# A change to a kernel

A Trainium2 kernel in raw Bass. Each change is traced through the code before it is run; then its result is given, and at the end why.

## The inputs

The reference program's inputs, by name, type and shape:

~~~text
L0_attn_x: float32 [2, 1024, 128]
L0_attn_w_dw: float32 [128, 3]
L0_attn_w_pw: float32 [128, 128]
L0_attn_w_qkv: float32 [384, 128]
L0_attn_w_o: float32 [128, 128]
L0_attn_w_gate: float32 [128, 128]
L0_attn_b_gate: float32 [128]
L0_attn_ln_g: float32 [128]
L0_attn_ln_b: float32 [128]
L0_attn_w_moe_gate: float32 [4, 128]
L0_attn_w1: float32 [4, 512, 128]
L0_attn_b1: float32 [4, 512]
L0_attn_w2: float32 [4, 128, 512]
L0_attn_b2: float32 [4, 128]
L0_ffn_wg: float32 [128, 8]
L0_ffn_w_gate: float32 [8, 128, 512]
L0_ffn_w_down: float32 [8, 512, 128]
L0_c: float32 [2, 128]
L0_wmod: float32 [128, 768]
~~~

## The kernel

This version passes the check below. Parts that the changes do not touch are left out, as marked.

~~~python
from contextlib import ExitStack
import concourse.bass as bass
from concourse import mybir
F32 = mybir.dt.float32
F32R = mybir.dt.float32r
BF16 = mybir.dt.bfloat16
U32 = mybir.dt.uint32
ALU = mybir.AluOpType
ACT = mybir.ActivationFunctionType
AX = mybir.AxisListType
P = 128
BATCH, SEQ, D = 2, 1024, 128
TOKENS = BATCH * SEQ
TILES = TOKENS // P
BT = 4
NBLK = TILES // BT
W = BT * P
TPB = SEQ // P
BPB = SEQ // W
HEADS = 16
DH = D // HEADS
M1 = DH + 1
CH = M1 * D
NH9 = M1 * HEADS
E1 = 4
FC = 4
E2 = 8
CAP = 2 * TOKENS // E2
SLOTS = E2 * CAP
ROW = D + 3
LINE1 = TOKENS + CAP
LINE2 = TOKENS
LN_EPS = 1e-5
DEN_EPS = 1e-6
BIG = 3.0e38
MOD = 6
S_DW, S_BG, S_LG, S_LB, S_MG, S_B1, S_WG, S_C = 0, 3, 4, 5, 6, 10, 26, 34
N_SMALL = 36
C_ID, C_TRI, C_BD, C_COS, C_SIN, C_REV, C_TOK, C_SLOT, C_TRASH = 0, 128, 256, 400, 464, 528, 536, 552, 556
N_CONST = C_TRASH + E2 * BT
def block_kernel(nc, x, small, proj, wmod, w1, w2, b2, w_up, w_down, const, cmask, out):
    with ExitStack() as ctx:
        def sb(name, shape, dt=F32):
            return ctx.enter_context(nc.sbuf_tensor(name, shape, dt))
        def sem(name):
            return ctx.enter_context(nc.semaphore(name))
        line1 = nc.dram_tensor("line1", (E2 * LINE1, ROW), F32).ap()
        line2 = nc.dram_tensor("line2", (E2 * LINE2, ROW), F32).ap()
        chosen = nc.dram_tensor("chosen", (2 * TOKENS + SLOTS, D), F32).ap()
        ps = ctx.enter_context(nc.psum_tensor("ps", [P, 8, 512], F32))
        B_D, B_Q, B_KV, B_M, B_UP, B_DN = 0, 1, 2, 4, (5, 6), 7
        c_sb = sb("c_sb", [P, N_CONST])
        cm_sb = sb("cm_sb", [P, 2, P], BF16)
        s_sb = sb("s_sb", [P, N_SMALL])
        proj_sb = sb("proj_sb", [P, 6 * P])
        ident = c_sb[:, C_ID:C_ID + P]
        tri = c_sb[:, C_TRI:C_TRI + P]
        headmask = c_sb[:, C_BD:C_BD + NH9]
        strict, ones = cm_sb[:, 0, :], cm_sb[:, 1, :]
# ... lines 60 to 113 left out
        lg = sb("lg", [P, BT, E2])
        gt_ = sb("gt_", [P, BT, E2])
        rt = sb("rt", [P, 4, BT, E2])
        rs = sb("rs", [P, 10, BT])
        oh = sb("oh", [P, TILES, 2 * E2])
        ohb = sb("ohb", [P, TILES, 2 * E2], BF16)
        before = sb("before", [P, NBLK, 2 * E2], BF16)
        chose = sb("chose", [P, 2 * E2])
        exps = sb("exps", [P, TILES, 2])
        loc = sb("loc", [P, TILES, 2])
        dest = sb("dest", [P, TILES, 2])
        past = sb("past", [P, BT])
        dest_i = sb("dest_i", [P, TILES, 2], U32)
        count = sb("count", [P, E2])
        count_i = sb("count_i", [P, E2], U32)
        second = sb("second", [P, E2, BT])
        trash = sb("trash", [P, E2, BT])
        addr = sb("addr", [P, 4, BT])
        row_w = sb("row_w", [P, E2, BT])
        back_i = sb("back_i", [P, E2, BT], U32)
        back = wide[:, 0:TILES * 2 * D].rearrange("p (k t d) -> p k t d", t=TILES, k=2)
        def rows(e):
            return phi[:, e % 2].rearrange("p t d -> p (t d)")[:, 0:BT * ROW].rearrange("p (t d) -> p t d", t=BT)
        L = lambda n: [sem(f"{n}_{i}") for i in range(NBLK)]
# ... lines 138 to 158 left out
            sem(n) for n in ("og_ps", "gate_ready", "x2T_ready", "x2_ps", "x2_ready", "xm_ready", "h2T_ps",
                             "h2T_ready", "h2_split"))
        mix_ps, mix_shift, mix_exp, mix_ready, gwT_ps, gwT_ready, b2_ps, acc_ready, x3_ready, h2_high = (
            sem(n) for n in ("mix_ps", "mix_shift", "mix_exp", "mix_ready", "gwT_ps", "gwT_ready", "b2_ps",
                             "acc_ready", "x3_ready", "h2_high"))
        up_ps, hid_ready, down_ps, down_added = (sem(n) for n in ("up_ps", "hid_ready", "down_ps", "down_added"))
        h3_ready, h3T_ps, h3T_ready, route_ps, route_shift, route_exp, onehot_ready, pos_ps, dest_ready = (
            sem(n) for n in ("h3_ready", "h3T_ps", "h3T_ready", "route_ps", "route_shift", "route_exp",
                             "onehot_ready", "pos_ps", "dest_ready"))
        count_ready, scattered = sem("count_ready"), [sem(f"scattered_{k}") for k in range(2)]
        moved = [sem(f"moved_{e}") for e in range(E2)]
        rows_in = [sem(f"rows_in_{e}") for e in range(E2)]
        rowsT_ps, rowsT_hi, rowsT_lo, eup_ps, ehid_ready, edown_ps, eout_ready, back_i_ready = (
            sem(n) for n in ("rowsT_ps", "rowsT_hi", "rowsT_lo", "eup_ps", "ehid_ready", "edown_ps", "eout_ready",
                             "back_i_ready"))
        chosen_written = [sem(f"chosen_written_{i}") for i in range(2)]
        back_in = L("back_in")
        both_ready, comb_ready, stored = sem("both_ready"), sem("comb_ready"), sem("stored")
        LAG = BT + 3
        STEPS = NBLK * E1 + LAG
        LAST = NBLK - 1
        LAST_BANKS = (7, 0, 1, 2)
        def live(blk):
            return 0 <= blk < NBLK
        def qkv_bank(t):
            blk, j = divmod(t, BT)
            return ((B_Q, B_KV, B_KV + 1, B_M), (B_Q, B_UP[0], B_UP[1], B_Q))[min(blk, 1)][j] if blk < 3 else B_Q
        def pw_bank(blk):
            return B_DN if 1 <= blk <= 2 else B_D
        def mix_bank(e):
            return B_KV if e == NBLK * E1 - 1 else B_DN
        def cols(ap, blk, pad):
            o = pad + (blk % BPB) * W
            return ap[:, blk // BPB, o:o + W]
        def wait_phi(engine, t):
            if t == 0:
                engine.wait_ge(phi0_ready, 1)
            else:
                engine.wait_ge(phi_ready, t // BT + 1)
        def up_weights(k):
            return (wuh, wul) if k // E1 == 1 else (w1h, w1l)
        def tiles(ap, blk):
            return ap[:, blk * BT:(blk + 1) * BT]
        def xstage(e):
            return (xh if e % 2 == 0 else xm)[:]
        def gelus(act, e):
            for c in range(FC):
                u = e * FC + c
                act.wait_ge(eup_ps, u + 1)
                if e >= 2 and c == 0:
                    act.wait_ge(edown_ps, e - 1)
                if e < 2 and c == 0:
                    act.wait_ge(down_ps, NBLK * E1)
                nc.scalar.activation(hid[:, e % 2, c, :], ps[:, 2 + c, :], ACT.Gelu).then_inc(ehid_ready, 1)
        block = ctx.enter_context(nc.Block())
        @block.sync
        def _(sp):
# ... lines 216 to 223 left out
            sp.dma_start(proj_sb[:], proj).then_inc(proj_in, 16)
            sp.dma_start(wst[:], w1).then_inc(wst_in[0], 16)
            for b in range(2, NBLK):
                sp.dma_start(tiles(x_sb, b), tiles(xv, b)).then_inc(x_in[b], 16)
            sp.dma_start(w2_sb[:], w2).then_inc(w2_in, 16)
            sp.dma_start(b2_sb[:], b2).then_inc(w2_in, 16)
            sp.dma_start(wd_sb[:], w_down).then_inc(wd_in, 16)
            sp.wait_ge(zero_ready, 1)
            for e in range(E2):
                sp.dma_start(line2[e * LINE2:e * LINE2 + CAP, :].rearrange("(p r) d -> p (r d)", p=P),
                             zero[:, 0:BT * ROW]).then_inc(zeroed, 16)
            cz = chosen[0:2 * TOKENS, :].rearrange("(p r) d -> p (r d)", p=P)
            for i in range(BT):
                sp.dma_start(cz[:, i * 1024:(i + 1) * 1024], zero).then_inc(zeroed, 16)
            for half in range(2):
                sp.wait_ge(w_split, E1 * (half + 1))
                sp.dma_start(wst[:], w_up[:, half * E1:(half + 1) * E1, :]).then_inc(wst_in[1 + half], 16)
            def append(e):
                sp.dma_start(line1[bass.ds(first[e] + e * LINE1, CAP), :],
                             line2[e * LINE2:e * LINE2 + CAP, :]).then_inc(moved[e], 16)
            sp.wait_ge(count_ready, 1)
            first = [sp.value_load(count_i[0:1, e:e + 1], min_val=0, max_val=CAP) for e in range(E2)]
            sp.wait_ge(scattered[1], 16 * TILES)
            append(0)
            append(1)
            sp.wait_ge(scattered[0], 16 * TILES)
            for e in range(E2):
                sp.wait_ge(moved[e], 16)
                if 1 <= e < E2 - 1:
                    append(e + 1)
                if e >= 2:
                    sp.wait_ge(rowsT_ps, e - 1)
                    sp.wait_ge(back_i_ready, e - 1)
                sp.dma_start(rows(e), line1[e * LINE1:e * LINE1 + CAP, :].rearrange("(t p) d -> p t d", p=P)) \
                    .then_inc(rows_in[e], 16)
            cv = chosen[0:2 * TOKENS, :].rearrange("(k t p) d -> p k t d", k=2, p=P)
            for half in chosen_written:
                sp.wait_ge(half, 16 * BT * E2 // 2)
            for b in range(NBLK):
                for k in range(2):
                    sp.dma_start(tiles(back[:, k], b), tiles(cv[:, k], b)).then_inc(back_in[b], 16)
            for b in range(NBLK):
                sp.wait_ge(comb_ready, b + 1)
                sp.dma_start(tiles(ov, b), tiles(x_sb, b)).then_inc(stored, 16)
            sp.wait_ge(stored, 16 * NBLK)
        @block.gpsimd
        def _(pool):
            g = nc.gpsimd
            n = [0]
            def step(ins):
                n[0] += 1
                ins.then_inc(pool_step, 1)
                return n[0]
# ... lines 277 to 283 left out
            last.then_inc(v_ones, 1)
            pool.wait_ge(pool_step, a)
            def inv_std(i, blk):
                pool.wait_ge(var_ready[i], blk + 1)
                a = step(g.tensor_scalar(tiles(ve[i], blk), tiles(mv[i], blk)[:, :, 1], LN_EPS, None, ALU.add))
                if i < 2:
                    a = step(g.tensor_scalar(tiles(shift[i], blk), tiles(mv[i], blk)[:, :, 0], -1.0, None, ALU.mult))
                pool.wait_ge(pool_step, a)
                ins = g.tensor_tensor(tiles(rstd[i], blk), tiles(ve[i], blk), mhalf[:], ALU.pow)
                if i == 2:
                    ins.then_inc(rstd_ready[i], 1)
                    return
                pool.wait_ge(pool_step, step(ins))
                g.tensor_tensor(tiles(shift[i], blk), tiles(shift[i], blk), tiles(rstd[i], blk), ALU.mult) \
                    .then_inc(rstd_ready[i], 1)
            def split(k):
                hi, lo = (w[:, k % E1, :] for w in up_weights(k))
                pool.wait_ge(w_high, k + 1)
                g.tensor_tensor(lo, wst[:, k % E1, :], hi.bitcast(F32), ALU.subtract).then_inc(w_split, 1)
            def difference(blk):
                pool.wait_ge(x1_ready, blk + 1)
                if blk >= 1:
                    pool.wait_ge(og_ps, blk)
                g.tensor_tensor(diff[:], cols(x1T, blk, 1), cols(x1T, blk, 0), ALU.subtract) \
                    .then_inc(diff_ready, 1)
            def residual3(blk):
                pool.wait_ge(down_added, (blk + 1) * E1)
                ga = modb[:, blk // BPB, 0, None, :].broadcast_to([P, BT, D])
                pool.wait_ge(pool_step, step(g.tensor_tensor(acc[:], acc[:], ga, ALU.mult)))
                g.tensor_tensor(tiles(x_sb, blk), acc[:], tiles(x_sb, blk), ALU.add).then_inc(x3_ready, 1)
            def rotate_sum(blk):
                pool.wait_ge(rot_parts, blk)
                a = phi[:, blk % 2]
                g.tensor_tensor(a, a, rot_b[:], ALU.add).then_inc(rot_ready, 1)
            def scatter(k, t):
                g.indirect_dma_start(out=(line1, line2)[k],
                                     out_offset=bass.IndirectOffsetOnAxis(dest_i[:, t, k:k + 1], 0),
                                     in_=h3r[:, t, :], in_offset=None).then_inc(scattered[k], 16)
            def scatters(blk):
                pool.wait_ge(dest_ready, blk + 1)
                for k in (1, 0):
                    for j in range(BT):
                        scatter(k, BT * blk + j)
            inv_std(0, 0)
            inv_std(0, 1)
            for s in range(STEPS):
                b, f = divmod(s, BT)
                if f == 3 and b >= 2 and live(b + 1):
                    rotate_sum(b + 1)
                if f == 2 and live(b - 1):
                    inv_std(1, b - 1)
# ... lines 335 to 353 left out
            for e in range(E2):
                for j in range(BT):
                    pool.wait_ge(eout_ready, BT * e + j + 1)
                    g.indirect_dma_start(out=chosen, out_offset=bass.IndirectOffsetOnAxis(back_i[:, e, j:j + 1], 0),
                                         in_=xstage(e)[:, j, :], in_offset=None).then_inc(chosen_written[e % 2], 16)
            for blk in range(NBLK):
                pool.wait_ge(back_in[blk], 32)
                a, b_ = tiles(back[:, 0], blk), tiles(back[:, 1], blk)
                g.tensor_tensor(a, a, b_, ALU.add).then_inc(both_ready, 1)
        @block.scalar
        def _(act):
# ... lines 365 to 367 left out
            def normalise(i, blk, src, dst, done):
                act.wait_ge(rstd_ready[i], blk + 1)
                for j in range(BT):
                    t = BT * blk + j
                    last = a_.activation(dst[:, j, :], src[:, t, :], ACT.Identity, bias=shift[i][:, t:t + 1],
                                         scale=rstd[i][:, t:t + 1])
                last.then_inc(done, 1)
            def modulation_rows():
                act.wait_ge(mod_ps, 2)
                for b in range(BATCH):
                    last = a_.activation(modb[:, b].rearrange("p m d -> p (m d)"), ps[:, B_UP[b], :], ACT.Copy)
                last.then_inc(modb_ready, 1)
            def high_part(k):
                act.wait_ge(wst_in[k // E1], 16)
                if k == E1:
                    act.wait_ge(zeroed, 16 * (E2 + BT))
                if k == 2 * E1:
                    act.wait_ge(up_ps, NBLK * E1 * FC)
                a_.activation(up_weights(k)[0][:, k % E1, :], wst[:, k % E1, :], ACT.Copy).then_inc(w_high, 1)
            def xhat(blk):
                if blk >= 1:
                    act.wait_ge(hT_ps, blk)
                normalise(0, blk, x_sb, xh, xh_ready)
            def xhat2(blk):
                if blk >= 1:
                    act.wait_ge(h2T_ps, blk)
                normalise(1, blk, x2, xm, xm_ready)
# ... lines 395 to 419 left out
            def phi_exp(blk):
                act.wait_ge(rot_ready, blk + 1)
                if blk >= 1:
                    act.wait_ge(phi_ready, blk)
                a_.activation(rot_b[:], phi[:, blk % 2], ACT.Exp)
                a_.activation(qk[:], phi[:, blk % 2], ACT.Relu).then_inc(exp_ready, 1)
            def qT_evac(t):
                act.wait_ge(qT_ps, t + 1)
                if t >= 2:
                    act.wait_ge(tail_ps, t - 1)
                a_.activation(qT[:, t % 2, :], ps[:, B_Q, 384:512], ACT.Copy).then_inc(qT_ready, 1)
            def attT_evac(t):
                blk, j = t // BT, t % BT
                act.wait_ge(attT_ps, t + 1)
                if j == 0 and blk >= 1:
                    act.wait_ge(x2_ps, blk)
                a_.activation(attT[:, j * P:(j + 1) * P], ps[:, B_Q, 384:512], ACT.Copy).then_inc(attT_ready, 1)
            def gate_evac(blk):
                act.wait_ge(og_ps, blk + 1)
                if blk >= 1:
                    act.wait_ge(x2T_ready, blk)
                a_.activation(gate[:], ps[:, B_Q, :], ACT.Tanh, bias=hbg[:, 0:1], scale=0.5) \
                    .then_inc(gate_ready, 1)
            def x2_evac(blk):
                act.wait_ge(x2_ps, blk + 1)
                a_.activation(tiles(x2, blk), ps[:, B_D, :].rearrange("p (t d) -> p t d", t=BT), ACT.Copy) \
                    .then_inc(x2_ready, 1)
# ... lines 447 to 457 left out
            def mix_exps(blk):
                act.wait_ge(mix_shift, blk + 1)
                a_.activation(sm[:], sm[:], ACT.Exp).then_inc(mix_exp, 1)
            def gwT_evac(blk):
                act.wait_ge(gwT_ps, blk + 1)
                if blk >= 1:
                    act.wait_ge(b2_ps, blk)
                a_.activation(gwT[:], ps[:, B_D, 0:P], ACT.Copy).then_inc(gwT_ready, 1)
            def silu(u):
                e = u // FC
                act.wait_ge(up_ps, u + 1)
                if e >= 2:
                    act.wait_ge(down_ps, e - 1)
                c = S_B1 + u % (E1 * FC)
                a_.activation(hid[:, e % 2, u % FC, :], ps[:, B_UP[u % 2], :], ACT.Silu,
                              bias=s_sb[:, c:c + 1]).then_inc(hid_ready, 1)
            def h3T_evac(blk):
                act.wait_ge(h3T_ps, blk + 1)
                if blk >= 1:
                    act.wait_ge(route_ps, blk)
                a_.activation(h3T[:], ps[:, B_D, :], ACT.Copy).then_inc(h3T_ready, 1)
            def route_exps(blk):
                act.wait_ge(route_shift, blk + 1)
                a_.activation(gt_[:], gt_[:], ACT.Exp).then_inc(route_exp, 1)
# ... lines 482 to 499 left out
                def silus(c0):
                    if 0 <= e < NBLK * E1:
                        for c in range(c0, c0 + 2):
                            silu(e * FC + c)
                def query(s):
                    if s < TILES:
                        qT_evac(s)
                def attended(s):
                    if 1 <= s <= TILES:
                        attT_evac(s - 1)
# ... lines 510 to 576 left out
        def _(dve):
            v = nc.vector
            n = [0]
            def step(ins):
                n[0] += 1
                ins.then_inc(dve_step, 1)
                return n[0]
            def after(k=None):
                dve.wait_ge(dve_step, n[0] if k is None else k)
            v.memset(hT[:, :, 0:2], 0.0).then_inc(pads_ready, 1)
            statistics = []
            def stats(i, blk, src):
                if statistics:
                    dve.wait_ge(*statistics[-1])
                statistics.append((var_ready[i], blk + 1))
                for j in range(BT):
                    step(v.bn_stats(st[:, j, :], src[:, j, :]))
                after()
                for j in range(BT):
                    last = v.bn_aggr(tiles(mv[i], blk)[:, j, :], st[:, j, :])
                last.then_inc(var_ready[i], 1)
            def modulation():
                dve.wait_ge(sc_ready, 1)
                v.tensor_copy(scb[:], scT[:, :, None].broadcast_to([P, 2, P])).then_inc(scb_ready, 1)
                v.tensor_scalar(hbg[:], s_sb[:, S_BG:S_BG + 1], 0.5, None, ALU.mult)
                dve.wait_ge(mod_ps, 1)
                v.tensor_copy(modT[:, 0, :], ps[:, B_D, 0:2])
                v.tensor_scalar(modT[:, 1, :], ps[:, B_D, 2:4], 1.0, None, ALU.add).then_inc(mod_ready, 1)
# ... lines 605 to 621 left out
            def ln1(blk):
                dve.wait_ge(x_in[blk], 16)
                stats(0, blk, tiles(x_sb, blk))
            def conv_taps(blk):
                dve.wait_ge(conv0_ready, blk + 1)
                h = hT[:, blk // BPB, (blk % BPB) * W:(blk % BPB) * W + W + 2]
                step(v.scalar_tensor_tensor(conv[:], h[:, 1:1 + W], s_sb[:, S_DW + 1:S_DW + 2], conv[:],
                                            ALU.mult, ALU.add))
                after()
                v.scalar_tensor_tensor(conv[:], h[:, 2:2 + W], s_sb[:, S_DW + 2:S_DW + 3], conv[:],
                                       ALU.mult, ALU.add).then_inc(conv_ready, 1)
            def residual1(blk):
                dve.wait_ge(pw_ps, blk + 1)
                ins = v.tensor_tensor(cols(x1T, blk, 1), ps[:, pw_bank(blk), :], cols(hT, blk, 2), ALU.add)
                if blk % BPB == 0:
                    step(ins)
                    after()
                    ins = v.tensor_copy(x1T[:, blk // BPB, 0:1], x1T[:, blk // BPB, 1:2])
                ins.then_inc(x1_ready, 1)
            def rotate(blk):
                dve.wait_ge(qkv_ready, BT * blk + BT)
                dve.wait_ge(phi_ready, blk)
                if blk >= 2:
                    dve.wait_ge(tail_ps, BT * (blk - 1))
                    dve.wait_ge(kv_ready, BT * (blk - 1))
                rotated(blk, 0, BT).then_inc(rot_parts, 1)
            def rotated(blk, j0, j1):
                nj = j1 - j0
                i = (blk % BPB * BT + j0) * DH
                cs, sn = (c_sb[:, c + i:c + i + nj * DH].rearrange("p (t e) -> p t e", t=nj)[:, :, None, :]
                          .broadcast_to([P, nj, 2 * HEADS, DH]) for c in (C_COS, C_SIN))
                q4 = qk[:, j0:j1].rearrange("p t (h e) -> p t h e", e=DH)
                v.tensor_tensor(phi[:, blk % 2, j0:j1].rearrange("p t (h e) -> p t h e", e=DH), q4, cs, ALU.mult)
                pair = lambda ap: ap.rearrange("p t h (f two) -> p t h f two", two=2)
                return v.tensor_tensor(pair(rot_b[:, j0:j1].rearrange("p t (h e) -> p t h e", e=DH)),
                                       pair(q4)[:, :, :, :, ::-1], pair(sn), ALU.mult)
# ... lines 658 to 673 left out
            def feature(blk):
                dve.wait_ge(exp_ready, blk + 1)
                v.scalar_tensor_tensor(phi[:, blk % 2], rot_b[:], 1.0, qk[:], ALU.min, ALU.add).then_inc(phi_ready, 1)
            def outer(t):
                blk, j = t // BT, t % BT
# ... lines 679 to 692 left out
            def attend(t):
# ... lines 694 to 698 left out
                v.tensor_tensor(qp[:, 0:DH * D].rearrange("p (m c) -> p m c", m=DH),
                                ps[:, B_KV:B_KV + 2, :].rearrange("p b (m c) -> p (b m) c", m=4),
                                q_[:, None, :].broadcast_to([P, DH, D]), ALU.mult).then_inc(cum_read, 1)
                dve.wait_ge(tail_ps, t + 1)
                a = step(v.tensor_tensor(qp[:, DH * D:CH], ps[:, B_M, 0:D], q_, ALU.mult))
                if not lastt:
                    v.tensor_tensor(state[:], ps[:, B_M, 2 * D + 16:2 * D + 16 + NH9], headmask, ALU.mult) \
                        .then_inc(state_ready, 1) if first else state_add(t)
                else:
                    v.tensor_copy(state[0:1, 0:1], state[0:1, 0:1]).then_inc(state_ready, 1)
# ... lines 709 to 724 left out
                v.tensor_tensor(att[:, t % 2, :].rearrange("p (h m) -> p m h", m=DH),
                                nd[:, r, 0:D].rearrange("p (m h) -> p m h", m=DH),
                                rden[:, 1, None, :].broadcast_to([P, DH, HEADS]), ALU.mult).then_inc(att_ready, 1)
            def state_add(t):
                a = step(v.tensor_tensor(gtmp[:, 0, 0:2].rearrange("p a d -> p (a d)")[:, 0:NH9],
                                         ps[:, B_M, 2 * D + 16:2 * D + 16 + NH9], headmask, ALU.mult))
                after(a)
                v.tensor_tensor(state[:], gtmp[:, 0, 0:2].rearrange("p a d -> p (a d)")[:, 0:NH9], state[:],
                                ALU.add).then_inc(state_ready, 1)
            def residual2(blk):
                dve.wait_ge(gate_ready, blk + 1)
                if blk >= 1:
                    dve.wait_ge(x2_ps, blk)
                step(v.scalar_tensor_tensor(x2T[:], gate[:], 1.0, ps[:, B_D, :], ALU.add, ALU.mult))
                after()
                v.scalar_tensor_tensor(x2T[:], x2T[:], 0.5, cols(x1T, blk, 1), ALU.mult, ALU.add) \
                    .then_inc(x2T_ready, 1)
            def ln2(blk):
                dve.wait_ge(x2_ready, blk + 1)
                stats(1, blk, tiles(x2, blk))
            def split2(blk):
                dve.wait_ge(h2_high, blk + 1)
                if blk >= 2:
                    dve.wait_ge(up_ps, (blk - 1) * E1 * FC)
                i = blk % 2
                v.tensor_tensor(h2l[:, i, :], h2T[:], h2h[:, i, :].bitcast(F32), ALU.subtract).then_inc(h2_split, 1)
            def mix_a(blk):
                dve.wait_ge(mix_ps, blk + 1)
                lp = ps[:, B_D, 0:BT * E1].rearrange("p (t e) -> p t e", t=BT)
                step(v.tensor_reduce(sm_r[:, 0, :], lp, AX.X, ALU.max))
                after()
                v.tensor_tensor(sm[:], lp, sm_r[:, 0, :, None].broadcast_to([P, BT, E1]), ALU.subtract) \
                    .then_inc(mix_shift, 1)
            def mix_b(blk):
                dve.wait_ge(mix_exp, blk + 1)
                step(v.tensor_reduce(sm_r[:, 0, :], sm[:], AX.X, ALU.add))
                after()
                step(v.reciprocal(sm_r[:, 1, :], sm_r[:, 0, :]))
                after()
                if blk == 0:
                    dve.wait_ge(v_ones, 1)
                v.tensor_tensor(gwp[:, blk % 2, 0:BT * E1].rearrange("p (t e) -> p t e", t=BT), sm[:],
                                sm_r[:, 1, :, None].broadcast_to([P, BT, E1]), ALU.mult).then_inc(mix_ready, 1)
            def acc_start(blk):
                dve.wait_ge(b2_ps, blk + 1)
                if blk >= 1:
                    dve.wait_ge(x3_ready, blk)
                v.tensor_tensor(acc[:], ps[:, B_Q, :].rearrange("p (t d) -> p t d", t=BT), tiles(x2, blk),
                                ALU.add).then_inc(acc_ready, 1)
                dve.wait_ge(acc_ready, blk + 1)
            def add_expert(e):
                dve.wait_ge(down_ps, e + 1)
                for j in range(BT):
                    c = j * E1 + e % E1
                    last = v.scalar_tensor_tensor(acc[:, j, :], ps[:, mix_bank(e), j * D:(j + 1) * D],
                                                  gwp[:, e // E1 % 2, c:c + 1], acc[:, j, :], ALU.mult, ALU.add)
                last.then_inc(down_added, 1)
                dve.wait_ge(down_added, e + 1)
            def residual3(blk):
                b = blk // BPB
                step(v.tensor_tensor(acc[:], acc[:], modb[:, b, 0, None, :].broadcast_to([P, BT, D]), ALU.mult))
                after()
                step(v.tensor_tensor(tiles(x_sb, blk), acc[:], tiles(x_sb, blk), ALU.add))
                after()
            def norm3(blk):
# ... lines 790 to 800 left out
                last.then_inc(h3_ready, 1)
            def bc(ap):
                return ap[:, :, None].broadcast_to([P, BT, E2])
            def route_a(blk):
                dve.wait_ge(route_ps, blk + 1)
                step(v.tensor_copy(lg[:], ps[:, B_D, 0:BT * E2].rearrange("p (t e) -> p t e", t=BT)))
                after()
                step(v.tensor_reduce(rs[:, 0, :], lg[:], AX.X, ALU.max))
                after()
                v.tensor_tensor(gt_[:], lg[:], bc(rs[:, 0, :]), ALU.subtract).then_inc(route_shift, 1)
            def first_of_max(src, mx, rank, onehot, onehot_b):
                rev = c_sb[:, None, C_REV:C_REV + E2].broadcast_to([P, BT, E2])
# ... lines 813 to 823 left out
            def route_b(blk):
                dve.wait_ge(route_exp, blk + 1)
                o = tiles(oh, blk)
                ob = tiles(ohb, blk)
                step(v.tensor_reduce(rs[:, 1, :], gt_[:], AX.X, ALU.add))
                after()
                step(v.reciprocal(rs[:, 2, :], rs[:, 1, :]))
                after()
                step(v.tensor_tensor(gt_[:], gt_[:], bc(rs[:, 2, :]), ALU.mult))
                after()
                first_of_max(gt_[:], rs[:, 3, :], rs[:, 4, :], o[:, :, 0:E2], ob[:, :, 0:E2])
                step(v.scalar_tensor_tensor(lg[:], o[:, :, 0:E2], -BIG, lg[:], ALU.mult, ALU.add))
                after()
                first_of_max(lg[:], rs[:, 5, :], rs[:, 6, :], o[:, :, E2:2 * E2], ob[:, :, E2:2 * E2])
                if blk == 0:
                    dve.wait_ge(v_ones, 1)
                v.tensor_reduce(chose[:], o.rearrange("p t e -> p e t"), AX.X, ALU.add).then_inc(onehot_ready, 1)
                dve.wait_ge(onehot_ready, blk + 1)
                if blk < LAST:
                    v.tensor_tensor(before[:, blk + 1, :], before[:, blk, :], chose[:], ALU.add)
                step(v.tensor_tensor(rt[:, 2], gt_[:], o[:, :, E2:2 * E2], ALU.mult))
                after()
                step(v.tensor_reduce(rs[:, 7, :], rt[:, 2], AX.X, ALU.add))
                after()
                step(v.tensor_tensor(rs[:, 8, :], rs[:, 3, :], rs[:, 7, :], ALU.add))
                after()
                step(v.tensor_scalar(rs[:, 8, :], rs[:, 8, :], 1e-9, None, ALU.max))
                after()
                step(v.reciprocal(rs[:, 9, :], rs[:, 8, :]))
                after()
                tail = tiles(h3r, blk)
                v.tensor_copy(tail[:, :, D], tiles(c_sb[:, C_TOK:C_TOK + TILES], blk))
                v.tensor_tensor(tail[:, :, D + 1], rs[:, 3, :], rs[:, 9, :], ALU.mult)
                step(v.tensor_tensor(rs[:, 8, :], rs[:, 7, :], rs[:, 3, :], ALU.subtract))
                for k, rsrc, length in ((0, 4, LINE1), (1, 6, LINE2)):
                    v.tensor_scalar(tiles(exps, blk)[:, :, k], rs[:, rsrc, :], -float(length), float(E2 * length),
                                    ALU.mult, ALU.add)
                after()
                step(v.tensor_tensor(tail[:, :, D + 2], rs[:, 8, :], rs[:, 9, :], ALU.mult))
                after()
            def route_c(blk):
                dve.wait_ge(pos_ps, blk + 1)
                o = tiles(oh, blk)
                pp = ps[:, B_D, 0:BT * 2 * E2].rearrange("p (t e) -> p t e", t=BT)
                for k in range(2):
                    step(v.tensor_tensor(rt[:, k], pp[:, :, k * E2:(k + 1) * E2], o[:, :, k * E2:(k + 1) * E2],
                                         ALU.mult))
                after()
                for k in range(2):
                    step(v.tensor_reduce(tiles(loc, blk)[:, :, k], rt[:, k], AX.X, ALU.add))
                after()
                step(v.tensor_scalar(past[:], tiles(loc, blk)[:, :, 0], float(CAP), float(CAP), ALU.is_ge, ALU.mult))
                step(v.tensor_tensor(tiles(dest, blk), tiles(loc, blk), tiles(exps, blk), ALU.add))
                after()
                first = tiles(dest, blk)[:, :, 0]
                step(v.tensor_tensor(first, first, past[:], ALU.add))
                after()
                v.tensor_copy(tiles(dest_i, blk), tiles(dest, blk)).then_inc(dest_ready, 1)
            def counts():
                dve.wait_ge(pos_ps, NBLK)
                step(v.tensor_scalar(count[:], ps[:, B_D, BT * 2 * E2:BT * 2 * E2 + E2], float(CAP), None, ALU.min))
                after()
                v.tensor_copy(count_i[:], count[:]).then_inc(count_ready, 1)
            def slot_kinds():
                slot = c_sb[:, None, C_SLOT:C_SLOT + BT].broadcast_to([P, E2, BT])
                step(v.tensor_tensor(second[:], slot, count[:, :, None].broadcast_to([P, E2, BT]), ALU.is_ge))
                after()
                step(v.scalar_tensor_tensor(trash[:], second[:], -float(TOKENS),
                                            c_sb[:, C_TRASH:].rearrange("p (e t) -> p e t", e=E2), ALU.mult, ALU.add))
                after()
            def row_addresses(e):
                dve.wait_ge(rows_in[e], 16)
# ... lines 896 to 970 left out
            add_expert(NBLK * E1 - 2)
            add_expert(NBLK * E1 - 1)
            residual3(LAST)
            stats(2, LAST, tiles(x_sb, LAST))
            route_c(LAST - 1)
            norm3(LAST)
            route_a(LAST)
            route_b(LAST)
            route_c(LAST)
            counts()
            slot_kinds()
            def low_part(e):
                dve.wait_ge(rowsT_hi, e + 1)
                if e >= 2:
                    dve.wait_ge(eup_ps, FC * (e - 1))
                v.tensor_tensor(h2l[:, e % 2, :], ps[:, e % 2, :], h2h[:, e % 2, :].bitcast(F32), ALU.subtract) \
                    .then_inc(rowsT_lo, 1)
            for e in range(2):
                row_addresses(e)
# ... lines 990 to 1012 left out
        def _(pe):
            m = nc.tensor
            freed = {}
            def claim(bank, reader, count):
                if bank in freed:
                    pe.wait_ge(*freed[bank])
                freed[bank] = (reader, count)
            def mm(o, l, r, start=True, stop=True):
                return m.matmul(o, l, r, start=start, stop=stop)
            def modulation():
                pe.wait_ge(mod_in, 16)
                pe.wait_ge(sc_ready, 1)
                claim(B_D, mod_ready, 1)
                for i in range(2):
                    last = mm(ps[:, B_D, 2 * i:2 * i + 2], wmod_sb[:, i * D:(i + 1) * D], scT[:])
                last.then_inc(mod_ps, 1)
            def modulation_rows():
                pe.wait_ge(scb_ready, 1)
                for b in range(BATCH):
                    last = mm(ps[:, B_UP[b], :], scb[:, b, :], wmod_sb[:, 2 * D:6 * D])
                last.then_inc(mod_ps, 1)
                freed[B_UP[0]] = freed[B_UP[1]] = (modb_ready, 1)
            def transposes(bank, src, src_ready, count, done, reader):
                pe.wait_ge(src_ready, count)
                claim(bank, reader, count)
                for j in range(BT):
                    last = m.transpose(ps[:, bank, j * P:(j + 1) * P], src[:, j], ident)
                last.then_inc(done, 1)
            def pointwise(blk):
                pe.wait_ge(conv_ready, blk + 1)
                if blk == 0:
                    pe.wait_ge(proj_in, 16)
                claim(pw_bank(blk), x1_ready, blk + 1)
                mm(ps[:, pw_bank(blk), :], proj_sb[:, 0:P], conv[:]).then_inc(pw_ps, 1)
            def qkv(t):
                blk = t // BT
                pe.wait_ge(x1_ready, blk + 1)
                bank = qkv_bank(t)
                claim(bank, qkv_ready, t + 1)
                o = 1 + (t % TPB) * P
                mm(ps[:, bank, 0:3 * D], x1T[:, blk // BPB, o:o + P], proj_sb[:, P:4 * P]).then_inc(qkv_ps, 1)
            def q_transpose(t):
                wait_phi(pe, t)
                claim(B_Q, qT_ready, t + 1)
                m.transpose(ps[:, B_Q, 384:512], phi[:, t // BT % 2, t % BT, 0:D], ident).then_inc(qT_ps, 1)
            def prefix(t):
# ... lines 1059 to 1063 left out
                mm(ps[:, B_KV, :], tri, kv_[:, 0:512])
                mm(ps[:, B_KV + 1, :], tri, kv_[:, 512:1024]).then_inc(cum_ps, 1)
                claim(B_M, tail_read, t + 1)
                if t % TPB != TPB - 1:
                    mm(ps[:, B_M, 2 * D + 16:2 * D + 16 + NH9], phi[:, blk % 2, j, D:2 * D], vx[:, blk % 2, j, :])
                if t % TPB != 0:
                    pe.wait_ge(qT_ready, t + 1)
                    pe.wait_ge(state_ready, t)
                    mm(ps[:, B_M, D:D + NH9], qT[:, t % 2, :], state[:])
                mm(ps[:, B_M, 0:D], tri, kv_[:, 1024:CH]).then_inc(tail_ps, 1)
            def att_transpose(t):
                pe.wait_ge(att_ready, t + 1)
                claim(B_Q, attT_ready, t + 1)
                m.transpose(ps[:, B_Q, 384:512], att[:, t % 2, :], ident).then_inc(attT_ps, 1)
            def out_and_gate(blk):
                pe.wait_ge(attT_ready, BT * (blk + 1))
                pe.wait_ge(diff_ready, blk + 1)
                claim(B_D, x2T_ready, blk + 1)
                mm(ps[:, B_D, :], proj_sb[:, 4 * P:5 * P], attT[:])
                claim(B_Q, gate_ready, blk + 1)
                mm(ps[:, B_Q, :], proj_sb[:, 5 * P:6 * P], diff[:]).then_inc(og_ps, 1)
            def x2_transposes(blk):
                pe.wait_ge(x2T_ready, blk + 1)
                claim(B_D, x2_ready, blk + 1)
                for j in range(BT):
                    last = m.transpose(ps[:, B_D, j * P:(j + 1) * P], x2T[:, j * P:(j + 1) * P], ident)
                last.then_inc(x2_ps, 1)
            def mix_logits(blk):
                pe.wait_ge(h2T_ready, blk + 1)
                claim(B_D, mix_shift, blk + 1)
                for j in range(BT):
                    last = mm(ps[:, B_D, j * E1:(j + 1) * E1], h2T[:, j * P:(j + 1) * P], s_sb[:, S_MG:S_MG + E1])
                last.then_inc(mix_ps, 1)
            def mix_weights_transpose(blk):
                pe.wait_ge(mix_ready, blk + 1)
                claim(B_D, gwT_ready, blk + 1)
                m.transpose(ps[:, B_D, 0:P], gwp[:, blk % 2, :], ident).then_inc(gwT_ps, 1)
            def mix_bias(blk):
                pe.wait_ge(gwT_ready, blk + 1)
                if blk == 0:
                    pe.wait_ge(w2_in, 32)
                claim(B_Q, acc_ready, blk + 1)
                for j in range(BT):
                    last = mm(ps[:, B_Q, j * D:(j + 1) * D], gwT[:], b2_sb[:, j, :])
                last.then_inc(b2_ps, 1)
            def three_pass(o, wh, wl, ah, al):
                mm(o, wh, ah, stop=False)
                mm(o, wh, al, start=False, stop=False)
                return mm(o, wl, ah, start=False)
            def up(u):
                e = u // FC
                blk, c = e // E1, u % FC
                pe.wait_ge(h2_split, blk + 1)
                if blk == 0:
                    pe.wait_ge(w_split, e + 1)
                claim(B_UP[u % 2], hid_ready, u + 1)
                w_ = slice(c * P, (c + 1) * P)
                three_pass(ps[:, B_UP[u % 2], :], w1h[:, e % E1, w_], w1l[:, e % E1, w_], h2h[:, blk % 2, :],
                           h2l[:, blk % 2, :]).then_inc(up_ps, 1)
            def down_tile(bank, j, w_, h, ready, count):
                for c in range(FC):
                    if j == 0:
                        pe.wait_ge(ready, count + c + 1)
                    last = mm(ps[:, bank, j * D:(j + 1) * D], h[:, c, j * P:(j + 1) * P], w_[:, c, :],
                              start=(c == 0), stop=(c == FC - 1))
                return last
            def down(bank, w_, h, done, ready, count):
                for j in range(BT):
                    last = down_tile(bank, j, w_, h, ready, count)
                last.then_inc(done, 1)
            def route_logits(blk):
                pe.wait_ge(h3T_ready, blk + 1)
                claim(B_D, route_shift, blk + 1)
                for j in range(BT):
                    last = mm(ps[:, B_D, j * E2:(j + 1) * E2], h3T[:, j * P:(j + 1) * P], s_sb[:, S_WG:S_WG + E2])
                last.then_inc(route_ps, 1)
            def positions(blk):
                pe.wait_ge(onehot_ready, blk + 1)
                claim(B_D, dest_ready, blk + 1)
                for j in range(BT):
                    t = BT * blk + j
                    o = ps[:, B_D, j * 2 * E2:(j + 1) * 2 * E2]
                    mm(o, strict, ohb[:, t, :], stop=False)
                    for i in range(BT * blk, t):
                        mm(o, ones, ohb[:, i, :], start=False, stop=False)
                    last = mm(o, ones, before[:, blk, :], start=False)
                if blk == LAST:
                    o = ps[:, B_D, BT * 2 * E2:(BT + 1) * 2 * E2]
                    for t in range(BT * blk, TILES):
                        mm(o, ones, ohb[:, t, :], start=(t == BT * blk), stop=False)
                    last = mm(o, ones, before[:, blk, :], start=False)
                last.then_inc(pos_ps, 1)
            def warm(products):
                if B_M in freed:
                    pe.wait_ge(*freed[B_M])
                for _ in range(products):
                    mm(ps[:, B_M, 0:2 * P], ones, cm_sb[:].rearrange("p m n -> p (m n)"))
            pe.wait_ge(small_in, 48)
            modulation()
            warm(7)
# ... lines 1164 to 1171 left out
                def ups(c0):
                    if 0 <= e < NBLK * E1:
                        for c in range(c0, c0 + 2):
                            up(e * FC + c)
                def downs(ahead=0):
                    k = e - 1 + ahead
                    if 0 <= k < NBLK * E1:
                        bank = mix_bank(k)
                        claim(bank, down_added, k + 1)
                        down(bank, w2_sb[:, k % E1], hid[:, k % 2], down_ps, hid_ready, k * FC)
                def attention(order):
                    for part in order:
                        if part == "q" and s < TILES:
                            q_transpose(s)
                        if part == "a" and 1 <= s <= TILES:
                            att_transpose(s - 1)
                        if part == "p" and s < TILES:
                            prefix(s)
# ... lines 1190 to 1250 left out
            def rows_transpose(e):
                pe.wait_ge(rows_in[e], 16)
                claim(e % 2, rowsT_lo, e + 1)
                for j in range(BT):
                    last = m.transpose(ps[:, e % 2, j * P:(j + 1) * P], rows(e)[:, j, 0:D], ident)
                last.then_inc(rowsT_ps, 1)
            def expert_up(e):
                pe.wait_ge(rowsT_lo, e + 1)
                pe.wait_ge(w_split, E1 + e + 1)
                wh, wl = up_weights(E1 + e)
                for c in range(FC):
                    u = e * FC + c
                    claim(2 + c, ehid_ready, u + 1)
                    w_ = slice(c * P, (c + 1) * P)
                    three_pass(ps[:, 2 + c, :], wh[:, e % E1, w_], wl[:, e % E1, w_], h2h[:, e % 2, :],
                               h2l[:, e % 2, :]).then_inc(eup_ps, 1)
            pe.wait_ge(moved[0], 16)
            warm(18)
            rows_transpose(0)
            rows_transpose(1)
            expert_up(0)
            pe.wait_ge(wd_in, 16)
            for e in range(E2):
                if e + 2 < E2:
                    rows_transpose(e + 2)
                if e + 1 < E2 - 1:
                    expert_up(e + 1)
# ... lines 1278 to 1285 left out
def kernel(**inputs):
# ... lines 1287 to 1313 left out
    sin = (np.repeat(np.sin(theta), 2, axis=1) * np.tile([-1, 1], DH // 2)).reshape(TPB, P, DH).transpose(1, 0, 2)
# ... lines 1315 to 1325 left out
    args = [nc.dram_tensor(k, v.shape, mybir.dt.from_np(v.dtype), kind="ExternalInput").ap()
            for k, v in arrays.items()]
    args.append(nc.dram_tensor("out", (BATCH, SEQ, D), F32, kind="ExternalOutput").ap())
# ... lines 1329 to 1332 left out
~~~

## The check

Each version is built for the chip and then run in the instruction-level simulator with its race detector on. The run must end, and the outputs must be finite and agree with the reference within bounds. A version can fail by a data race, a semaphore race, a deadlock, NaN or inf, wrong values, a read of memory that it has not written, or a refusal by the build. The simulator fills memory that was never written with NaN and refuses most reads of bytes that still belong to an earlier tile.

## Change 1, to the kernel above

~~~diff
--- before.py
+++ after.py
@@ -28,8 +28,7 @@
 CAP = 2 * TOKENS // E2
 SLOTS = E2 * CAP
 ROW = D + 3
-LINE1 = TOKENS + CAP
-LINE2 = TOKENS
+LINE = 2 * SLOTS + TOKENS
 LN_EPS = 1e-5
 DEN_EPS = 1e-6
 BIG = 3.0e38
@@ -44,8 +43,7 @@
             return ctx.enter_context(nc.sbuf_tensor(name, shape, dt))
         def sem(name):
             return ctx.enter_context(nc.semaphore(name))
-        line1 = nc.dram_tensor("line1", (E2 * LINE1, ROW), F32).ap()
-        line2 = nc.dram_tensor("line2", (E2 * LINE2, ROW), F32).ap()
+        line = nc.dram_tensor("line", (LINE, ROW), F32).ap()
         chosen = nc.dram_tensor("chosen", (2 * TOKENS + SLOTS, D), F32).ap()
         ps = ctx.enter_context(nc.psum_tensor("ps", [P, 8, 512], F32))
         B_D, B_Q, B_KV, B_M, B_UP, B_DN = 0, 1, 2, 4, (5, 6), 7
@@ -120,12 +118,11 @@
         before = sb("before", [P, NBLK, 2 * E2], BF16)
         chose = sb("chose", [P, 2 * E2])
         exps = sb("exps", [P, TILES, 2])
-        loc = sb("loc", [P, TILES, 2])
+        loc = sb("loc", [P, 3, BT])
         dest = sb("dest", [P, TILES, 2])
-        past = sb("past", [P, BT])
+        past = sb("past", [P, 2, BT])
         dest_i = sb("dest_i", [P, TILES, 2], U32)
         count = sb("count", [P, E2])
-        count_i = sb("count_i", [P, E2], U32)
         second = sb("second", [P, E2, BT])
         trash = sb("trash", [P, E2, BT])
         addr = sb("addr", [P, 4, BT])
@@ -165,8 +162,7 @@
         h3_ready, h3T_ps, h3T_ready, route_ps, route_shift, route_exp, onehot_ready, pos_ps, dest_ready = (
             sem(n) for n in ("h3_ready", "h3T_ps", "h3T_ready", "route_ps", "route_shift", "route_exp",
                              "onehot_ready", "pos_ps", "dest_ready"))
-        count_ready, scattered = sem("count_ready"), [sem(f"scattered_{k}") for k in range(2)]
-        moved = [sem(f"moved_{e}") for e in range(E2)]
+        scattered = [sem(f"scattered_{k}") for k in range(2)]
         rows_in = [sem(f"rows_in_{e}") for e in range(E2)]
         rowsT_ps, rowsT_hi, rowsT_lo, eup_ps, ehid_ready, edown_ps, eout_ready, back_i_ready = (
             sem(n) for n in ("rowsT_ps", "rowsT_hi", "rowsT_lo", "eup_ps", "ehid_ready", "edown_ps", "eout_ready",
@@ -230,7 +226,7 @@
             sp.dma_start(wd_sb[:], w_down).then_inc(wd_in, 16)
             sp.wait_ge(zero_ready, 1)
             for e in range(E2):
-                sp.dma_start(line2[e * LINE2:e * LINE2 + CAP, :].rearrange("(p r) d -> p (r d)", p=P),
+                sp.dma_start(line[e * CAP:(e + 1) * CAP, :].rearrange("(p r) d -> p (r d)", p=P),
                              zero[:, 0:BT * ROW]).then_inc(zeroed, 16)
             cz = chosen[0:2 * TOKENS, :].rearrange("(p r) d -> p (r d)", p=P)
             for i in range(BT):
@@ -238,23 +234,13 @@
             for half in range(2):
                 sp.wait_ge(w_split, E1 * (half + 1))
                 sp.dma_start(wst[:], w_up[:, half * E1:(half + 1) * E1, :]).then_inc(wst_in[1 + half], 16)
-            def append(e):
-                sp.dma_start(line1[bass.ds(first[e] + e * LINE1, CAP), :],
-                             line2[e * LINE2:e * LINE2 + CAP, :]).then_inc(moved[e], 16)
-            sp.wait_ge(count_ready, 1)
-            first = [sp.value_load(count_i[0:1, e:e + 1], min_val=0, max_val=CAP) for e in range(E2)]
-            sp.wait_ge(scattered[1], 16 * TILES)
-            append(0)
-            append(1)
-            sp.wait_ge(scattered[0], 16 * TILES)
+            for k in range(2):
+                sp.wait_ge(scattered[k], 16 * TILES)
             for e in range(E2):
-                sp.wait_ge(moved[e], 16)
-                if 1 <= e < E2 - 1:
-                    append(e + 1)
                 if e >= 2:
                     sp.wait_ge(rowsT_ps, e - 1)
                     sp.wait_ge(back_i_ready, e - 1)
-                sp.dma_start(rows(e), line1[e * LINE1:e * LINE1 + CAP, :].rearrange("(t p) d -> p t d", p=P)) \
+                sp.dma_start(rows(e), line[e * CAP:(e + 1) * CAP, :].rearrange("(t p) d -> p t d", p=P)) \
                     .then_inc(rows_in[e], 16)
             cv = chosen[0:2 * TOKENS, :].rearrange("(k t p) d -> p k t d", k=2, p=P)
             for half in chosen_written:
@@ -316,12 +302,14 @@
                 a = phi[:, blk % 2]
                 g.tensor_tensor(a, a, rot_b[:], ALU.add).then_inc(rot_ready, 1)
             def scatter(k, t):
-                g.indirect_dma_start(out=(line1, line2)[k],
+                g.indirect_dma_start(out=line,
                                      out_offset=bass.IndirectOffsetOnAxis(dest_i[:, t, k:k + 1], 0),
                                      in_=h3r[:, t, :], in_offset=None).then_inc(scattered[k], 16)
             def scatters(blk):
                 pool.wait_ge(dest_ready, blk + 1)
                 for k in (1, 0):
+                    if k == 0 and blk >= 1:
+                        pool.wait_ge(scattered[1], 16 * BT * blk)
                     for j in range(BT):
                         scatter(k, BT * blk + j)
             inv_std(0, 0)
@@ -855,35 +843,38 @@
                 v.tensor_copy(tail[:, :, D], tiles(c_sb[:, C_TOK:C_TOK + TILES], blk))
                 v.tensor_tensor(tail[:, :, D + 1], rs[:, 3, :], rs[:, 9, :], ALU.mult)
                 step(v.tensor_tensor(rs[:, 8, :], rs[:, 7, :], rs[:, 3, :], ALU.subtract))
-                for k, rsrc, length in ((0, 4, LINE1), (1, 6, LINE2)):
-                    v.tensor_scalar(tiles(exps, blk)[:, :, k], rs[:, rsrc, :], -float(length), float(E2 * length),
+                for k, rsrc, base in ((0, 4, E2 * CAP), (1, 6, E2 * CAP + CAP - 1)):
+                    v.tensor_scalar(tiles(exps, blk)[:, :, k], rs[:, rsrc, :], -float(CAP), float(base),
                                     ALU.mult, ALU.add)
                 after()
                 step(v.tensor_tensor(tail[:, :, D + 2], rs[:, 8, :], rs[:, 9, :], ALU.mult))
                 after()
             def route_c(blk):
                 dve.wait_ge(pos_ps, blk + 1)
-                o = tiles(oh, blk)
-                pp = ps[:, B_D, 0:BT * 2 * E2].rearrange("p (t e) -> p t e", t=BT)
+                o = tiles(oh, blk).rearrange("p t (k e) -> p k t e", k=2)
+                pp = ps[:, B_D, 0:BT * 2 * E2].rearrange("p (t k e) -> p k t e", t=BT, k=2)
+                firsts = ps[:, B_D, None, BT * 2 * E2:BT * 2 * E2 + E2].broadcast_to([P, BT, E2])
                 for k in range(2):
-                    step(v.tensor_tensor(rt[:, k], pp[:, :, k * E2:(k + 1) * E2], o[:, :, k * E2:(k + 1) * E2],
-                                         ALU.mult))
-                after()
-                for k in range(2):
-                    step(v.tensor_reduce(tiles(loc, blk)[:, :, k], rt[:, k], AX.X, ALU.add))
-                after()
-                step(v.tensor_scalar(past[:], tiles(loc, blk)[:, :, 0], float(CAP), float(CAP), ALU.is_ge, ALU.mult))
-                step(v.tensor_tensor(tiles(dest, blk), tiles(loc, blk), tiles(exps, blk), ALU.add))
-                after()
-                first = tiles(dest, blk)[:, :, 0]
-                step(v.tensor_tensor(first, first, past[:], ALU.add))
+                    step(v.tensor_tensor(rt[:, k], pp[:, k], o[:, k], ALU.mult))
+                step(v.tensor_tensor(rt[:, 2], firsts, o[:, 1], ALU.mult))
+                after()
+                step(v.tensor_reduce(loc[:], rt[:, 0:3], AX.X, ALU.add))
+                after()
+                slot, base = (ap[:].rearrange("p (b t) k -> p b k t", t=BT)[:, blk] for ap in (dest, exps))
+                step(v.tensor_tensor(past[:, 1, :], loc[:, 1, :], loc[:, 2, :], ALU.add))
+                v.tensor_scalar(past[:, 0, :], loc[:, 0, :], float(CAP), float(SLOTS), ALU.is_ge, ALU.mult)
+                v.tensor_tensor(slot[:, 0], base[:, 0], loc[:, 0, :], ALU.add)
+                v.tensor_tensor(slot[:, 1], base[:, 1], loc[:, 1, :], ALU.subtract)
+                after()
+                step(v.tensor_scalar(past[:, 1, :], past[:, 1, :], float(CAP), float(SLOTS), ALU.is_ge, ALU.mult))
+                after()
+                step(v.tensor_tensor(slot, slot, past[:], ALU.add))
                 after()
                 v.tensor_copy(tiles(dest_i, blk), tiles(dest, blk)).then_inc(dest_ready, 1)
             def counts():
                 dve.wait_ge(pos_ps, NBLK)
                 step(v.tensor_scalar(count[:], ps[:, B_D, BT * 2 * E2:BT * 2 * E2 + E2], float(CAP), None, ALU.min))
                 after()
-                v.tensor_copy(count_i[:], count[:]).then_inc(count_ready, 1)
             def slot_kinds():
                 slot = c_sb[:, None, C_SLOT:C_SLOT + BT].broadcast_to([P, E2, BT])
                 step(v.tensor_tensor(second[:], slot, count[:, :, None].broadcast_to([P, E2, BT]), ALU.is_ge))
@@ -1147,11 +1138,10 @@
                     for i in range(BT * blk, t):
                         mm(o, ones, ohb[:, i, :], start=False, stop=False)
                     last = mm(o, ones, before[:, blk, :], start=False)
-                if blk == LAST:
-                    o = ps[:, B_D, BT * 2 * E2:(BT + 1) * 2 * E2]
-                    for t in range(BT * blk, TILES):
-                        mm(o, ones, ohb[:, t, :], start=(t == BT * blk), stop=False)
-                    last = mm(o, ones, before[:, blk, :], start=False)
+                o = ps[:, B_D, BT * 2 * E2:(BT + 1) * 2 * E2]
+                for t in range(BT * blk, BT * blk + BT):
+                    mm(o, ones, ohb[:, t, :], start=(t == BT * blk), stop=False)
+                last = mm(o, ones, before[:, blk, :], start=False)
                 last.then_inc(pos_ps, 1)
             def warm(products):
                 if B_M in freed:
@@ -1264,7 +1254,7 @@
                     w_ = slice(c * P, (c + 1) * P)
                     three_pass(ps[:, 2 + c, :], wh[:, e % E1, w_], wl[:, e % E1, w_], h2h[:, e % 2, :],
                                h2l[:, e % 2, :]).then_inc(eup_ps, 1)
-            pe.wait_ge(moved[0], 16)
+            pe.wait_ge(scattered[0], 16 * (TILES - 1))
             warm(18)
             rows_transpose(0)
             rows_transpose(1)
~~~

### Trace

1. The hunks, in diff order.
- Constants: `LINE1`, `LINE2` become `LINE = 2 * SLOTS + TOKENS` (10240 rows).
- DRAM: `line1` and `line2` become one `line`.
- SBUF: `loc` is [P,3,BT], `past` is [P,2,BT], `count_i` is gone.
- Semaphores: `count_ready` and `moved` are gone.
- sync: zeroing targets `line[e*CAP:(e+1)*CAP]`; appends and value loads are gone; `rows(e)` loads from `line` after both `scattered` totals.
- gpsimd: scatters go to `line`; for k == 0 and blk >= 1 there is a wait `scattered[1] >= 16*BT*blk`.
- vector: new `exps` bases, a rewritten `route_c`, and `counts` without its last copy.
- tensor: the totals of both choices (bank B_D, columns 64:80; first choices in 64:72) are formed in every block; the warm-up waits on `scattered[0] >= 16*(TILES-1)`.

2. Sizes. CAP = 2*2048/8 = 512, SLOTS = 4096, TILES = 16, BT = 4, NBLK = 4. With rank r = 8 - e, the first base is 4096 - 512r = 512e and the second base is 4607 - 512r = 512e + 511. First choices fill upward and second choices downward. Both bases match the zeroed ranges.

3. Does this keep the capacity rule? A second choice at position q is kept when the final count of firsts plus q is below 512. In `route_c`, `past[:, 1]` tests q plus the firsts through this block. An earlier second at 511 - q that a later block's first needs is overwritten by that first, provided the second lands before it. The first at 511 - q exists exactly when firsts + q reaches 512, so the rule holds, but it depends on write order between blocks.

4. Bounds. An overflowing first reaches at most 3584 + 2047 + 4096 = 9727, under 10240. An overflowing second for e = 0 reaches 4607 - q, at or above 4096 while q <= 511. A larger q would put it in another expert's slots. That needs over 512 seconds for one expert, which the printed lines neither show nor exclude.

5. Operand shapes. `pp` has dims p,k,t,e and `pp[:, k]` is [P,4,8], matching `o[:, k]`. `firsts` broadcasts columns 64:72 to [P,4,8]. Each product takes one PSUM input, which the Trainium skill on PSUM allows for VectorE. The reduction of `rt[:, 0:3]` yields [P,3,4], the shape of `loc`. `slot` and `base` are [P,2,4], the shape of `past`. These fit.

6. Vector ordering inside `route_c`. The unstepped writes of `past[:, 0]`, `slot[:, 0]` and `slot[:, 1]` are followed by a stepped operation on `past[:, 1]` and `after()`, and only then read. The Trainium skill on VectorE says the queue is strict FIFO and that one intervening operation or a semaphore removes the stale read; both are here.

7. Positions in PSUM. For blk = 0 the extra group covers tiles 0 to 3 plus `before[:, 0, :]`; for blk = 3, tiles 12 to 15 plus `before[:, 3, :]`. Its start clears the bank's bits, but the four position groups are already finished and their data stays. The output ends at column 80 of 512. `last` is the extra group's final matmul, so `pos_ps` covers everything.

8. Are the zero fills before the scatters? Firsts now hit zeroed rows too. ScalarE waits `zeroed >= 192`, the total of 12 DMAs, in `high_part(4)`; Pool's `split(4)` waits on `w_high`. Where Pool's split stands relative to `scatters` is in left-out lines, so this is not judged.

9. The new Pool wait, run by hand. For blk = 0, four k = 1 scatters raise `scattered[1]` by up to 64, and four k = 0 scatters follow with no wait. For blk = 1, the loop takes k = 1 first and issues four more scatters on `scattered[1]`, so 128 increments are outstanding or done; then comes `pool.wait_ge(scattered[1], 64)`. Must those 64 come from block 0? The Trainium skill on DMA says each of the 16 engines posts its own +1 and that two DMAs in flight sharing a semaphore can fill each other's count. Block 1's early engines can supply increments while a block 0 scatter still has an engine outstanding.

10. Does any other line close it? No wait on `scattered[1]` stands between block 0's seconds and block 1's. `dest_ready >= 2` comes from VectorE and says nothing about block 0's DMAs. Blocks 2 and 3 repeat it: 192 issued against 128, and 256 issued against 192. Sharing the Pool queue does not help, since the skill gives start order, not completion order of writes. This wait can be met by different increments, and it is the one protecting the overwrite of step 3.

11. The warm-up wait, `pe.wait_ge(scattered[0], 240)`. The total is 256 from 16 scatters, so 240 can be made of any mix. No data is taken on this count alone, because `rows_transpose(0)` waits `rows_in[0]` after both totals. It is still an ambiguous wait value.

12. The removed `count_ready` chain. `counts()` reads `ps[:, B_D, 64:72]`, bank 0, after `route_c(LAST)` has raised `dest_ready` to 4. Who next writes bank 0? `rows_transpose(0)` targets `ps[:, 0, ...]`; its claim waits at most for `dest_ready >= 4` unless left-out lines changed the bank's owner, and its `rows_in[0]` depends on `scattered`, hence again on `dest_ready`. Formerly sync waited on `count_ready`, after the read. No printed line now orders the read in `counts` before the transpose. Two DMA trips separate them in time, but no semaphore does. This is a data race too.

13. The other loads. Sync waits 256 on both semaphores, the full totals, before reading `line`, so those waits are unambiguous. `rows(e)` for e >= 2 keeps its reuse waits. The dropped `moved` waits have no remaining user.

14. Weighing. No hang and no illegal operand appears. Two ordering faults remain: the shared-count wait on `scattered[1]`, met already in block 1 and present on every schedule, and the unordered bank 0 read in `counts`, met only after the last block. The earlier one is a semaphore whose threshold different DMAs' increments can meet. The forecast is a failure by semaphore race, with a data race on bank 0 as the next candidate.

Verdict before the run: it fails with a semaphore race (chance of passing: 7 in 100).

### Result

The version failed with a semaphore race.

~~~text
SemaphoreRace: Pool (I-291) waits for semaphore $192 scattered_1 >= 64, which can be met by Pool (I-246) (incremented it to 16), Pool (I-249) (incremented it to 32), Pool (I-252) (incremented it to 48), Pool (I-255) (incremented it to 64) and also by Pool (I-279) (incremented it to 80), Pool (I-282) (incremented it to 96), Pool (I-285) (incremented it to 112), Pool (I-288) (incremented it to 128): on hardware the wait may pass after either.
~~~

## Trying a fix

Steps 9 and 10 found this: I-291 is block 1's wait for `scattered_1 >= 64`, with I-279 to I-288 as its rival increments. The wait must precede those scatters. Steps 11 and 12 name two further faults, the 240 count and bank 0, mended here too.

~~~diff
--- before.py
+++ after.py
@@ -309,5 +309,5 @@
                 pool.wait_ge(dest_ready, blk + 1)
                 for k in (1, 0):
-                    if k == 0 and blk >= 1:
+                    if k == 1 and blk >= 1:
                         pool.wait_ge(scattered[1], 16 * BT * blk)
                     for j in range(BT):
@@ -968,6 +968,6 @@
             route_a(LAST)
             route_b(LAST)
+            counts()
             route_c(LAST)
-            counts()
             slot_kinds()
             def low_part(e):
@@ -1255,5 +1255,5 @@
                     three_pass(ps[:, 2 + c, :], wh[:, e % E1, w_], wl[:, e % E1, w_], h2h[:, e % 2, :],
                                h2l[:, e % 2, :]).then_inc(eup_ps, 1)
-            pe.wait_ge(scattered[0], 16 * (TILES - 1))
+            pe.wait_ge(scattered[0], 16 * TILES)
             warm(18)
             rows_transpose(0)
~~~

Each Pool wait now stands where exactly `64 * blk` increments have been issued, so only the earlier seconds can meet it, and later firsts overwrite landed rows. 256 is the full `scattered[0]` total. `counts()` now reads bank 0 before the last `dest_ready`, which the scatters and thus `rows_in[0]` follow. No wait cycle arises. The risk left is a collision of overflow rows in `line`, or an expert with over 512 seconds. Chance of passing: 83 in 100.

The patched version passed the check.

The run confirms the three edits together; no hunk ran alone, and the patched version was not run on a chip. The first edit cures the wait. It gives up an overlap: each later block's seconds now also wait for the earlier seconds. The word "must" above is too strong: with a semaphore for each block's seconds, the wait could have stayed in front of the firsts. Step 12's bank 0 fault rested partly on left-out claims. Still to mend is step 4's bound: seconds beyond 512 for expert 0, or beyond `512 * (e + 1)` for expert `e`, can reach another expert's rows.

## Why change 1 failed

By the Trainium skill's page on DMA, the increments of two DMAs in flight can fill one count, so a wait proves its DMAs only if later ones are ordered after it or after those counted. Before the change, firsts and seconds went to separate tensors, and the appends read the seconds only after the full total of `scattered[1]`. On a chip an early pass could let an old second land after, and overwrite, a first in its slot.

The trace in hindsight. The forecast was right, and steps 9 and 10 decided it. Step 11 was right that 240 of 256 is ambiguous, but step 14 left it out when it counted two remaining ordering faults. Step 12's bank 0 doubt was never shown by a message; in the patched version `counts()` precedes the last `dest_ready` increment, so the doubt is absent there. Step 8 left Pool's order open on left-out lines.

Step 6 names the wrong page for one fact: the strict FIFO queue of VectorE stands on the pages on PSUM and TensorE.

To carry over. When a wait is added for earlier DMAs on a shared semaphore, list the increments that it does not count: the wait proves those DMAs landed only if each of these is ordered after the wait or after the increments that it counts.
